# A change to a kernel

A Trainium2 kernel in Tile. Each change is traced through the code before it is run; then its result is given, and at the end why.

## The inputs

The reference program's inputs, by name, type and shape:

~~~text
x: float32 [64, 64, 256]
ctx_1024: float32 [64, 256, 256]
mask_BxS2_bf0: bool [64, 256]
L0_xattn_Wq: float32 [256, 256]
L0_xattn_bq: float32 [256]
L0_xattn_Wk: float32 [256, 256]
L0_xattn_bk: float32 [256]
L0_xattn_Wv: float32 [256, 256]
L0_xattn_bv: float32 [256]
L0_xattn_Wo: float32 [256, 256]
L0_xattn_bo: float32 [256]
L0_attn_Wq: float32 [256, 128]
L0_attn_Wk: float32 [256, 128]
L0_attn_Wg1: float32 [256, 16]
L0_attn_Wg2: float32 [16, 128]
L0_attn_Wv: float32 [256, 256]
L0_attn_Wg: float32 [256, 256]
L0_attn_bg: float32 [256]
L0_attn_Wo: float32 [256, 256]
L0_ffn_shared_gate: float32 [256, 704]
L0_ffn_shared_up: float32 [256, 704]
L0_ffn_shared_down: float32 [704, 256]
L0_ffn_routed_gate: float32 [7, 256, 704]
L0_ffn_routed_up: float32 [7, 256, 704]
L0_ffn_routed_down: float32 [7, 704, 256]
L0_ffn_Wr: float32 [256, 7]
L0_ffn_routing_bias: float32 [7]
~~~

## The kernel

This version passes the check below. Parts that the changes do not touch are left out, as marked.

~~~python
from contextlib import ExitStack
import numpy as np
import concourse.bass as bass
import concourse.tile as tile
from concourse import mybir
from concourse._compat import with_exitstack
F32 = mybir.dt.float32
U8 = mybir.dt.uint8
U32 = mybir.dt.uint32
I32 = mybir.dt.int32
F32R = mybir.dt.float32r
BF16 = mybir.dt.bfloat16
AF = mybir.ActivationFunctionType
ALU = mybir.AluOpType
PSUM = bass.MemoryType.PSUM
DRAM = bass.MemoryType.DRAM
P = 128
D = 256
NB = 64
SQ = 64
SK = 256
H = 16
TB = 512
TQ = 256
NT = 2
HID = 704
TT = 256
NTT = TT // P
NTILE = (2 * NB * SQ + 7 * (TT - 1)) // TT
NL, TL = 2, 2 * P
NU = NB * SQ // TL
SHARED_FIRST = 12
WK = 2 * HID
WCOLS = 2 * WK + 6 * D
WCUT = (0, WK, 2 * WK, WCOLS)
EPS = 1e-5
NEG = -(2.0 ** 127)
_CONST = [
    ("ident", P), ("rope", 3 * SK), ("causal", SK), ("causT", SQ), ("parity", 2), ("iota", 8), ("mean", P), ("head", H),
    ("ltri", P), ("tile_no", 64), ("slot_no", P + 1), ("token", NB * SQ // P),
]
_AT, _W = {}, 0
# ... lines 43 to 45 left out
def _constants():
    p = np.arange(P)
    c = {}
    c["ident"] = np.eye(P)
    inv = (np.float32(1.0) / np.float32(10000.0) ** (np.arange(0, 16, 2, dtype=np.float32) / np.float32(16))).astype(np.float32)
    t = (np.arange(SK, dtype=np.float32)[None, :] * inv[:, None]).astype(np.float32)
    cos, sin = np.cos(t)[(p // 8) % 8], np.sin(t)[(p // 8) % 8]
    c["rope"] = np.concatenate([-sin, cos, sin], 1)
    i = (p % SQ)[:, None]
    j = np.arange(SK)[None, :]
    c["causal"] = np.where(j - i >= SK - SQ + 1, NEG, 0.0)
    c["parity"] = ((p // 8) % 2)[:, None] == np.arange(2)[None, :]
    c["causT"] = c["causal"][0:SQ, P:].T
    c["iota"] = np.broadcast_to(np.arange(8)[None, :], (P, 8))
    c["mean"] = ((p // 8)[:, None] == (p // 8)[None, :]) / 16.0
    c["head"] = ((p // 8)[:, None] == np.arange(H)[None, :]) / 16.0
    c["ltri"] = p[:, None] < p[None, :]
    c["tile_no"] = np.broadcast_to(TT * np.arange(64)[None, :], (P, 64))
    c["slot_no"] = np.concatenate([np.broadcast_to(p[None, :], (P, P)), p[:, None]], 1)
    c["token"] = p[:, None] + P * np.arange(NB * SQ // P)[None, :] - NB * SQ
    main = np.concatenate([np.asarray(c[n], np.float32).reshape(P, w) for n, w in _CONST], 1)
    return np.ascontiguousarray(main)
@with_exitstack
def perceiver_layer(ctx: ExitStack, tc: tile.TileContext, a: dict, out: bass.AP):
    nc = tc.nc
    x = a["x"]
    keep = ctx.enter_context(tc.tile_pool(name="keep", bufs=1))
    def const(pool, name):
        lo, hi = _AT[name]
        t = pool.tile([P, hi - lo], F32, tag=f"c_{name}", name=f"c_{name}")
        nc.sync.dma_start(t, a["const"][:, lo:hi])
        return t
    def rows(pool, name, k=2):
        src = a[name]
        t = pool.tile([P, k, src.shape[1]], F32, tag=f"w_{name}", name=f"w_{name}")
        nc.sync.dma_start(t, src.rearrange("(k p) n -> p k n", p=P))
        return t
    def column(pool, name):
        t = pool.tile([P, 2], F32, tag=f"v_{name}", name=f"v_{name}")
        nc.sync.dma_start(t, a[name])
        return t
    def spread(pool, name):
        n = a[name].shape[0]
        t = pool.tile([P, n], F32, tag=f"s_{name}", name=f"s_{name}")
        nc.sync.dma_start(t, a[name].unsqueeze(0).to_broadcast([P, n]))
        return t
    ident = const(keep, "ident")
    eps = keep.tile([P, 1], F32, tag="eps", name="eps")
    nc.vector.memset(eps, EPS)
    dr = ctx.enter_context(tc.tile_pool(name="dram", bufs=1, space=DRAM))
    xn_d = dr.tile([NB * SQ + P, D], F32, tag="xn_d", name="xn_d")
    xs_d = dr.tile([NB * SQ, D], F32, tag="xs_d", name="xs_d")
    tiles = lambda t, lo, n: t[lo * P : (lo + n) * P, :].rearrange("(t p) d -> p t d", p=P)
    NG = NB * SQ // P
    logit = keep.tile([P, 7, NG], F32, tag="logit", name="logit")
    def split(hi, lo, src, eng):
        nc.scalar.copy(hi, src)
        eng.tensor_sub(lo, src, hi.bitcast(F32))
    half = keep.tile([P, NT], F32, tag="half", name="half")
    nc.vector.memset(half, -0.5)
    def layernorm(xb, xn, sb, nt=NT):
        st = sb.tile([P, NT, 6], F32, tag="ln_st", name="ln_st", bufs=2)
        mv = sb.tile([P, NT, 2], F32, tag="ln_mv", name="ln_mv", bufs=2)
        rs = sb.tile([P, NT], F32, tag="ln_rs", name="ln_rs", bufs=2)
        for t in range(nt):
            nc.vector.bn_stats(st[:, t, :], xb[:, t, :])
            nc.vector.bn_aggr(mv[:, t, :], st[:, t, :])
        nc.vector.tensor_scalar_add(rs[:, 0:nt], mv[:, 0:nt, 1], EPS)
        nc.gpsimd.tensor_tensor(rs[:, 0:nt], rs[:, 0:nt], half[:, 0:nt], ALU.pow)
        for t in range(nt):
            nc.vector.tensor_scalar(
                xn[:, t, :], xb[:, t, :], mv[:, t, 0:1], rs[:, t : t + 1], ALU.subtract, ALU.mult
            )
    la = ctx.enter_context(ExitStack())
    lw = la.enter_context(tc.tile_pool(name="law", bufs=1))
    ls = la.enter_context(tc.tile_pool(name="la", bufs=1))
    lp = la.enter_context(tc.tile_pool(name="lap", bufs=1, space=PSUM))
    ld = la.enter_context(tc.tile_pool(name="ladram", bufs=2, space=DRAM))
    def parts(shape, tag, pool, bufs=1):
        return tuple(
            pool.tile(shape, F32R, tag=f"{tag}_{s}", name=f"{tag}_{s}", bufs=bufs) for s in "hl"
        )
    def weight(name, pool, stage):
        n = a[name].shape[1]
        w = parts([P, 2, n], f"w_{name}", pool)
        t = stage[0].tile([P, 2, D], F32, tag=stage[1], name="w_st", bufs=stage[2])
        nc.sync.dma_start(t[:, :, 0:n], a[name].rearrange("(k p) n -> p k n", p=P))
        split(w[0], w[1], t[:, :, 0:n], nc.vector)
        return w
    def project(pt, w, cols, xT):
        i = 0
        for k in range(2):
            for u, v in ((0, 0), (1, 0), (0, 1)):
                nc.tensor.matmul(pt, w[u][:, k, cols], xT[v][:, k, :], start=(i == 0), stop=(i == 5))
                i += 1
    def project_rows(pt, xT, cols, w):
        i = 0
        for k in range(2):
            for u, v in ((0, 0), (0, 1), (1, 0)):
                nc.tensor.matmul(pt, xT[u][:, k, cols], w[v][:, k, :], start=(i == 0), stop=(i == 5))
                i += 1
    running, now = [], 0
    def spawn(steps, lag=0):
        running.append([now, steps, lag])
    def run_due():
        for r in list(running):
            while r[0] <= now:
                tc.cur_priority += r[2]
                wait = next(r[1], None)
                tc.cur_priority -= r[2]
                if wait is None:
                    running.remove(r)
                    break
                r[0] += wait
    class turns:
        pools, n = [], 0
        @classmethod
        def tile(cls, shape, dt, name):
            cls.n += 1
            pool, tag, bufs = cls.pools[cls.n % len(cls.pools)]
            return pool.tile(shape, dt, tag=tag, name=name, bufs=bufs)
    PM = 1
    LAG, LBANKS = 0, 2
    pace = [PM]
    VB, SB_, CY, CM = 4, 2, 1, 1
    QMUL, OADD = (1, 3, 5, 7), ()
    wl = {}
    done = [0]
    def linear_attention(u):
        one = lambda tag, bufs, shape=(P, TL): ls.tile(list(shape), F32, tag=tag, name=tag, bufs=bufs)
        two = lambda t: t.unsqueeze(1).to_broadcast([P, 2, TL])
        lps = lambda shape: turns.tile(shape, F32, name="l_ps")
        def turned(xn):
            pt = lps([P, 2, TL])
            for k in range(2):
                for t in range(NL):
                    nc.tensor.transpose(
                        pt[:, k, t * P : (t + 1) * P], xn[:, t, k * P : (k + 1) * P], ident
                    )
            return pt
        xn = one("xr", 2, (P, NL, D))
        nc.sync.dma_start(xn, tiles(xs_d, u * NL, NL))
        yield 2
        layernorm(xn, xn, ls, NL)
        yield 2
        xT = parts([P, 2, TL], "xT", ls, 2)
        split(xT[0], xT[1], turned(xn), nc.vector)
        yield 1
        st = one("l_st", 1, (P, 3, TL))
        k, q, g = (st[:, i, :] for i in range(3))
        sd = ld.tile([P, 3 * TL], F32, tag="sd", name="sd")
        pt = lps([P, 2, TL])
        project(pt[:, 0, :], wl["Wk"], slice(0, P), xT)
        project(pt[:, 1, :], wl["g12"], slice(0, P), xT)
        nc.scalar.mul(k, pt[:, 0, :], 8 ** -0.5)
        lt = one("l_t", 1)
        nc.scalar.activation(lt, pt[:, 1, :], AF.Abs)
        nc.vector.tensor_scalar_min(g, pt[:, 1, :], 0.0)
        nc.scalar.activation(lt, lt, AF.Exp, scale=-1.0)
        nc.scalar.activation(lt, lt, AF.Ln, bias=1.0)
        nc.vector.tensor_sub(g, g, lt)
        nc.scalar.activation(g, g, AF.Exp, scale=1.0 / 16.0)
        nc.vector.memset(g.rearrange("p (b s) -> p b s", s=SQ)[:, :, 0:1], 0.0)
        yield 1
        pt = lps([P, TL])
        project(pt, wl["Wq"], slice(0, P), xT)
        nc.scalar.copy(q, pt)
        nc.sync.dma_start(sd, st.rearrange("p i t -> p (i t)"))
        yield 1
        def load(d):
            t = one("l_vb", VB, (P, 3, TL))
            src = sd.rearrange("(h d) t -> h d t", d=8)[:, d, :]
            nc.sync.dma_start(
                t.rearrange("p i t -> p (i t)"), src.unsqueeze(1).to_broadcast([H, 8, 3 * TL])
            )
            return t
        loaded = {i: load(i) for i in range(VB - 1)}
        v = one("l_v", 2, (P, 2, TL))
        pt = lps([P, 2, TL])
        for c in range(2):
            project(pt[:, c, :], wl["Wv"], slice(c * P, (c + 1) * P), xT)
        nc.scalar.copy(v, pt)
        yield 1
        gate = one("l_gate", 2, (P, 2, TL))
        o = one("l_o", 2, (P, 2, TL))
        for d in range(8):
            if d + VB - 1 < 8:
                loaded[d + VB - 1] = load(d + VB - 1)
            t = loaded.pop(d)
            k, q, g = (t[:, i, :] for i in range(3))
            s = one("l_s", SB_, (P, 2, TL))
            nc.vector.tensor_mul(s, v, two(k))
            for c in range(2):
                nc.vector.tensor_tensor_scan(s[:, c, :], g, s[:, c, :], 0.0, ALU.mult, ALU.add)
            if d == 0:
                nc.gpsimd.tensor_mul(o, s, two(q))
            else:
                (nc.vector if d in QMUL else nc.gpsimd).tensor_mul(s, s, two(q))
                (nc.vector if d in OADD else nc.gpsimd).tensor_add(o, o, s)
            if d == 0:
                pt = lps([P, 2, TL])
                for c in range(2):
                    project(pt[:, c, :], wl["Wg"], slice(c * P, (c + 1) * P), xT)
                nc.vector.tensor_tensor(
                    gate, pt, wl["bg"].unsqueeze(2).to_broadcast([P, 2, TL]), ALU.add
                )
            if d == 2:
                nc.scalar.activation(gate, gate, AF.Silu)
            if d % 2 == 1:
                yield 1 + CY
        yield CM
        pt = lps([P, TL])
        for c in range(2):
            nc.tensor.matmul(pt, wl["mean"], o[:, c, :], start=(c == 0), stop=(c == 1))
        nc.vector.tensor_tensor(o, o, two(pt), ALU.subtract)
        sq = one("l_x", 1, (P, 2, TL))
        nc.scalar.activation(sq, o, AF.Square)
        nc.gpsimd.tensor_mul(o, o, gate)
        yield 1
        vt = lps([P, NL, H])
        for t in range(NL):
            for c in range(2):
                nc.tensor.matmul(
                    vt[:, t, :], sq[:, c, t * P : (t + 1) * P], wl["head"], start=(c == 0), stop=(c == 1)
                )
        y, z, w = (one(t, 1, (P, NL, H)) for t in ("n_y", "n_z", "n_w"))
        nc.vector.tensor_scalar_add(z, vt, EPS)
        nc.scalar.activation(y, z, AF.Ln)
        nc.scalar.activation(y, y, AF.Exp, scale=-0.5)
        nc.vector.tensor_mul(w, y, y)
        nc.vector.tensor_mul(w, w, z)
        nc.vector.tensor_scalar(w, w, -0.5, 1.5, ALU.mult, ALU.add)
        nc.vector.tensor_mul(y, y, w)
        ye = one("l_t", 1, (P, NL, P))
        nc.vector.tensor_copy(
            ye.rearrange("p t (h e) -> p t h e", e=8), y.unsqueeze(3).to_broadcast([P, NL, H, 8])
        )
        yield 1
        pt = lps([P, TL])
        for t in range(NL):
            nc.tensor.transpose(pt[:, t * P : (t + 1) * P], ye[:, t, :], ident)
        nc.vector.tensor_tensor(o, o, two(pt), ALU.mult)
        oT = parts([P, 2, TL], "xT", ls, 2)
        split(oT[0], oT[1], o, nc.gpsimd)
        xb = one("xb", 1, (P, NL, D))
        nc.sync.dma_start(xb, tiles(xs_d, u * NL, NL))
        yield 1
        pt = lps([P, NL, D])
        for t in range(NL):
            project_rows(pt[:, t, :], oT, slice(t * P, (t + 1) * P), wl["Wo"])
        nc.vector.tensor_tensor(xb, xb, pt, ALU.add)
        nc.sync.dma_start(tiles(xs_d, u * NL, NL), xb)
        yield 1
        layernorm(xb, xb, ls, NL)
        nc.sync.dma_start(tiles(xn_d, u * NL, NL), xb)
        yield 1
        xT = one("l_x", 1, (P, 2, TL))
        nc.scalar.copy(xT, turned(xb))
        yield 1
        pt = lps([P, NL, 8])
        for t in range(NL):
            for k in range(2):
                nc.tensor.matmul(
                    pt[:, t, 0:7], xT[:, k, t * P : (t + 1) * P], wl["r"][:, k, :],
                    start=(k == 0), stop=(k == 1),
                )
        nc.vector.tensor_tensor(
            logit[:, :, u * NL : (u + 1) * NL].rearrange("p e g -> p g e"), pt[:, :, 0:7],
            wl["rb"].unsqueeze(1).to_broadcast([P, NL, 7]), ALU.mult,
        )
    def load_linear_attention():
        for n in ("Wq", "Wk", "Wv", "Wg", "Wo"):
            wl[n] = weight(f"at_{n}", lw, (ls, "l_o", 2))
        wl["bg"] = column(lw, "at_bg")
        wl["mean"], wl["head"] = const(lw, "mean"), const(lw, "head")
        wl["r"], wl["rb"] = rows(lw, "ff_Wr"), spread(lw, "ff_rb")
        w = wl["g12"] = parts([P, 2, P], "w_g12", lw)
        g1 = ls.tile([16, D], F32, tag="l_o", name="g1", bufs=2)
        g2 = ls.tile([16, P], F32, tag="l_o", name="g2", bufs=2)
        nc.sync.dma_start(g1, a["at_Wg1T"])
        nc.sync.dma_start(g2, a["at_Wg2"])
        pt = turns.tile([P, 2, P], F32, name="g12_ps")
        for k in range(2):
            nc.tensor.matmul(pt[:, k, :], g1[:, k * P : (k + 1) * P], g2, start=True, stop=True)
        split(w[0], w[1], pt, nc.vector)
    units = [0, 0, 0]
    def linear_attention_unit(u):
        for n in linear_attention(u):
            yield n * pace[0]
        units[1] += 1
    def more_linear_attention(ready, pace):
        if units[0] < min(ready, NU) and now >= units[2]:
            spawn(linear_attention_unit(units[0]), LAG)
            units[0] += 1
            units[2] = now + pace
    with ExitStack() as mix:
        cw = mix.enter_context(tc.tile_pool(name="mixw", bufs=1, side="right"))
        sb = mix.enter_context(tc.tile_pool(name="mix", bufs=1, side="right"))
        ps = mix.enter_context(tc.tile_pool(name="mixps", bufs=2, space=PSUM, side="right"))
        dm = mix.enter_context(tc.tile_pool(name="mixdram", bufs=2, space=DRAM))
        EB = 4
        turns.pools = [(lp, "l", 1)]
        BANKS = dict(sc=2, pt=2, av=1, kv=1, q=1)
        def psum(shape, tag, name):
            return ps.tile(shape, F32, tag=tag, name=name, bufs=BANKS[tag])
        def normed_T(xn, tag):
            xT = parts([P, 2, TQ], tag, sb)
            for k in range(2):
                pt = psum([P, TQ], QT, "ln_ps")
                for t in range(TQ // P):
                    nc.tensor.transpose(pt[:, t * P : (t + 1) * P], xn[:, t, k * P : (k + 1) * P], ident)
                split(xT[0][:, k, :], xT[1][:, k, :], pt, nc.vector)
                yield 1
            return xT
        wq = weight("xa_Wq", cw, (sb, "pr", EB))
        bq = column(cw, "xa_bq")
        bk = column(cw, "xa_bk")
        rtab = const(cw, "rope")
        CB, OB = 2, 2
        KS, KG, VS, VG = 13, 1, 2, 0
        V_, G_ = nc.vector, nc.gpsimd
        KADD, KSUB, CSUB = V_, G_, G_
        QT, OT = "q", "q"
        NST = 3
        KA, KC = 96, 98
        kst = [cw.tile([P, 8, SK], F32R, tag=f"kst{i}", name=f"kst{i}") for i in range(NST)]
        qst = [cw.tile([P, 8, 2, SQ], F32R, tag=f"qst{i}", name=f"qst{i}") for i in range(NST)]
        for t in kst:
            nc.gpsimd.memset(t[96:98].bitcast(F32), 1.0)
        ctxs, cTs, vs, kds, qds = {}, {}, {}, {}, {}
        def load_ctx(bp):
            t = sb.tile([P, 2, 2 * SK], F32, tag="ctx", name="ctx")
            nc.sync.dma_start(t, a["ctxT"][bp])
            ctxs[bp] = t
        load_ctx(0)
        wk = weight("xa_Wk", cw, (sb, "pr", EB))
        wv = weight("xa_Wv", cw, (sb, "pr", EB))
        causal = const(cw, "causal")
        parity = const(cw, "parity")
        padT = cw.tile([P, 2, NB], F32, tag="padT", name="padT")
        m8 = sb.tile([NB, SK], U8, tag="pad", name="m8")
        nc.sync.dma_start(m8, a["mask"])
        mf = sb.tile([NB, SK], F32, tag="neg", name="mf", bufs=2)
        nc.vector.tensor_copy(mf, m8)
        pt = psum([P, 2, NB], "kv", "pad_ps")
        for c in range(2):
            nc.tensor.transpose(pt[:, c, :], mf[:, c * P : (c + 1) * P], ident[0:NB, 0:NB])
        nc.vector.tensor_copy(padT, pt)
        open_ = cw.tile([P, NB], F32, tag="open", name="open")
        nc.vector.tensor_scalar(open_, padT[:, 1, :], -1.0, 1.0, ALU.mult, ALU.add)
        nc.vector.tensor_scalar_mul(padT, padT, NEG)
        causT = const(cw, "causT")
        ident_r = cw.tile([P, P], F32R, tag="ident_r", name="ident_r")
        nc.vector.tensor_copy(ident_r, ident)
        def rope(w, b, xT, n, scale, order, dst, tag):
            nt = TQ if tag == "q" else TB
            r = nt // n
            T = sb.tile([P, 2, nt], F32, tag=f"T_{tag}", name="T")
            t2 = sb.tile([P, 2, nt], F32, tag=f"t2_{tag}", name="t2")
            v3 = lambda t: t.rearrange("p (r n) -> p r n", n=n)
            if tag == "q":
                part_of = lambda t, e: v3(t[:, e, :])
            else:
                part_of = lambda t, e: t.rearrange("p b (e t) -> p b e t", e=2)[:, :, e, :]
            for g, (o, d) in enumerate(((SK, T), (0, t2))):
                pt = psum([P, nt], QT if tag == "q" else tag, "qk_ps")
# ... lines 412 to 430 left out
        def queries(g):
            xn = sb.tile([P, TQ // P, D], F32, tag="xn", name="xn")
            nc.sync.dma_start(xn, tiles(x, g * TQ // P, TQ // P))
            yield 2
            layernorm(xn, xn, sb, TQ // P)
            yield 2
            xT = yield from normed_T(xn, "qT")
            qds[g] = dm.tile([3, 2, 16, 8, TQ], F32, tag="qd", name="qd", bufs=3)
            yield from rope(wq, bq, xT, SQ, 0.25, (0, 1, 0), qds[g], "q")
        def keys(bp):
            c = ctxs.pop(bp)
            cT = parts([P, 2, 2 * SK], "ctx", sb, CB)
            cTs[bp] = cT
            for k in range(2):
                split(cT[0][:, k, :], cT[1][:, k, :], c[:, k, :], CSUB)
            if bp + 1 < NB // 2:
                load_ctx(bp + 1)
            yield 2
            kds[bp] = dm.tile([2, 2, 2, 16, 8, SK], F32, tag="kd", name="kd", bufs=2)
            yield from rope(wk, bk, cT, SK, 1.0, (0, 1), kds[bp], "kv")
# ... lines 451 to 463 left out
        NV = 4
        vst = [cw.tile([P, 2, H, 17], F32, tag=f"vst{i}", name=f"vst{i}") for i in range(NV)]
        for t in vst:
            nc.gpsimd.memset(t, 1.0)
        av = ps.tile([P, 2, 2, 2, 2, 32], F32, tag="av", name="av", bufs=1)
# ... lines 469 to 471 left out
        def scores_begin(b):
# ... lines 473 to 481 left out
            if b % 2 == 0:
                qas[0] = sb.tile([KA, 8, 2 * SQ], F32, tag="qa", name="qa", bufs=1)
# ... lines 484 to 491 left out
            if b % 4 == 0:
                pads[0] = sb.tile([P, 4, SK], U8, tag="pad", name="pad")
# ... lines 494 to 497 left out
            neg = sb.tile([P, SK], F32, tag="neg", name="neg", bufs=2)
            nc.vector.scalar_tensor_tensor(neg, pad, NEG, causal, ALU.mult, ALU.min)
            cz = sb.tile([P, SQ], F32R, tag="cz", name="cz", bufs=3)
            nc.scalar.mul(cz, causT, open_[:, b : b + 1])
            mx = sb.tile([P, 8], F32, tag="mx", name="mx", bufs=2)
            negs[b], mxs[b] = (neg, cz), mx
        def maxima(b, g):
# ... lines 505 to 513 left out
            for i in range(2):
                n = 2 * g + i
                junk = sb.tile([P, SK], BF16, tag="junk", name="junk", bufs=2)
# ... lines 517 to 520 left out
        def maxima_rows(b):
            pt = psum([8, P], "sc", "mx_ps")
            nc.tensor.transpose(pt, mxs.pop(b), ident)
            mT = sb.tile([8, 2, P], F32R, tag="mT", name="mT", bufs=1)
            split(mT[:, 0, :], mT[:, 1, :], pt, nc.vector)
            md = dm.tile([2, 8, P], F32, tag="md", name="md")
            nc.sync.dma_start(md.rearrange("s n q -> n s q"), mT.bitcast(F32))
            nc.sync.dma_start(
                qst[b % NST][KA:KC].rearrange("s n h q -> s n (h q)").bitcast(F32), md
            )
        def exponentials(b, half, c2):
# ... lines 532 to 545 left out
            e = sb.tile([P, 4, P], F32, tag="pr", name="pr", bufs=EB)
            nc.scalar.activation(e, pt, AF.Exp, bias=padT[:, c2, b : b + 1])
            exps[b, half, c2] = e
        def values_part(b, half):
            v = vs[b]
            e = [exps.pop((b, half, c2)) for c2 in range(2)]
            for k in range(2):
                for c2 in range(2):
                    for j in range(4):
                        h = 4 * (2 * half + k) + j
                        nc.tensor.matmul(
                            av[32 * j : 32 * j + 17, b % 2, half, :, k, :], v[:, c2, h, :],
                            e[c2][:, h // 2 % 4, SQ * (h % 2) : SQ * (h % 2 + 1)],
                            start=(c2 == 0), stop=(c2 == 1), tile_position=(0, 32 * j),
                        )
        def values_over_sums(b):
            if b % 2 == 0:
                outs[b // 2] = sb.tile([P, 2, 2, SQ], F32, tag="ot", name="ot", bufs=OB)
            qd = sb.tile([P, 8, 32], F32, tag="qd", name="qd", bufs=1)
            nc.vector.transpose(qd.rearrange("p n d -> p (n d)"), av[:, b % 2].rearrange("p i s k q -> p (i s k q)"))
            rc = sb.tile([P, 8], F32, tag="rc", name="rc", bufs=2)
            nc.vector.reciprocal(rc, qd[:, :, 16])
            on = sb.tile([P, 8, 16], F32, tag="on", name="on", bufs=1)
            nc.vector.tensor_tensor(on, qd[:, :, 0:16], rc.unsqueeze(2).to_broadcast([P, 8, 16]), ALU.mult)
            nc.vector.transpose(outs[b // 2][:, :, b % 2, :], on.rearrange("p (i n) d -> p i (n d)", i=2))
        def attention_out(h):
            xb = sb.tile([P, D], F32, tag="xo", name="xo", bufs=2)
# ... lines 573 to 578 left out
            pt = psum([P, D], OT, "o_ps")
            project_rows(pt, on, slice(0, P), wo)
            nc.vector.tensor_tensor(xb, xb, pt, ALU.add)
            nc.sync.dma_start(xs_d[h * P : (h + 1) * P, :], xb)
            done[0] += 1
        def run_all(*steps):
            for f in steps:
                for _ in f:
                    pass
        run_all(queries(0), keys(0), keys(1))
        QS, CO, SB = 20, 8, 3
        S0, QP = 2, 4 * TQ // SQ
        LA_, LP = 48, 32
        wo = weight("xa_Wo", cw, (sb, "pr", EB))
        load_linear_attention()
        bo = spread(cw, "xa_bo")
        bv = column(cw, "xa_bv")
        wos = sb.tile([P, 2, D], F32, tag="pr", name="w_st", bufs=EB)
        nc.sync.dma_start(wos, a["xa_Wo"].rearrange("(k p) n -> p k n", p=P))
        bvb = sb.tile([P, 2, P], F32, tag="pr", name="bvb", bufs=EB)
        nc.vector.tensor_copy(bvb, bv.unsqueeze(2).to_broadcast([P, 2, P]))
        pt = psum([P, D], "kv", "bo_ps")
        for k in range(2):
            nc.tensor.matmul(pt, bvb[:, k, :], wos[:, k, :], start=(k == 0), stop=(k == 1))
        nc.vector.tensor_tensor(bo, bo, pt, ALU.add)
        at = {"q": 1, "k": 2, "v": 0}
        for now in range(-S0, 4 * NB + CO + 5):
            b, g = divmod(now, 4)
            c, k = divmod(now - CO, 4)
            if now >= CO + 2 and k % 2 == 0:
                d, part = (c, 0) if k == 2 else (c - 1, 1)
                if 0 <= d < NB:
                    values_part(d, part)
# ... lines 612 to 617 left out
            if 0 <= b < NB:
                maxima(b, g)
                if g == 3:
                    maxima_rows(b)
            if g == SB and 0 <= b + 1 < NB:
                scores_begin(b + 1)
            while at["v"] < NB // 2 and now >= 8 * at["v"] - VS:
                spawn(values(at["v"]))
                at["v"] += 1
            while at["k"] < NB // 2 and now >= 8 * at["k"] - KS:
                spawn(keys(at["k"]))
                at["k"] += 1
            while at["q"] < NB * SQ // TQ and now >= QP * at["q"] - QS:
                spawn(queries(at["q"]))
                at["q"] += 1
            if now >= LA_:
                more_linear_attention(done[0] // NL, LP)
            run_due()
        while done[0] < NG:
            now += 1
            run_due()
    lp2 = la.enter_context(tc.tile_pool(name="lap2", bufs=1, space=PSUM))
    turns.pools = [(lp, "l", 1), (lp2, "l", LBANKS - 1)]
    pace[0] = 1
    with ExitStack() as moe:
        wp = moe.enter_context(tc.tile_pool(name="moew", bufs=1, side="right"))
        sb = moe.enter_context(tc.tile_pool(name="moe", bufs=2, side="right"))
        ps = moe.enter_context(tc.tile_pool(name="moeps", bufs=2, space=PSUM, side="right"))
        more = {}
        turn_ps = lambda shape, name: turns.tile(shape, F32, name=name) if more else ps.tile(shape, F32, tag="l", name=name, bufs=1)
        def end_linear_attention():
            la.close()
            more["sb"] = moe.enter_context(tc.tile_pool(name="moe2", bufs=2))
            turns.pools = [(ps, "l", 1), (moe.enter_context(tc.tile_pool(name="moe2ps", bufs=1, space=PSUM)), "l", LBANKS)]
        iota = const(wp, "iota")
        ltri = const(wp, "ltri")
        tile_no = const(wp, "tile_no")
        slot_no = const(wp, "slot_no")
        token = const(wp, "token")
        zero = wp.tile([P, D], F32, tag="zero", name="zero")
        nc.vector.memset(zero, 0.0)
        nc.sync.dma_start(xn_d[NB * SQ :, :], zero)
        nc.sync.dma_start(out[NB * SQ :, :], zero)
        NS = NTILE * TT // P
        tokU = wp.tile([P, NS], U32, tag="tokU", name="tokU")
        slot_score = wp.tile([P, NS], F32, tag="slot_score", name="slot_score")
        expI = wp.tile([1, NTILE], I32, tag="expI", name="expI")
        def dispatch():
            one = lambda tag, shape, dt=F32: more["sb"].tile(shape, dt, tag=tag, name=tag, bufs=1)
            f2 = lambda t: t.rearrange("p e g -> p (e g)")
            over_e = lambda t: t.rearrange("p e g -> p g e")
            nc.scalar.activation(logit, logit, AF.Sigmoid)
            iota_b = iota[:, 0:7].unsqueeze(2).to_broadcast([P, 7, NG])
            iota_8 = one("d_iota", [P, 7, NG])
            nc.vector.tensor_scalar_add(iota_8, iota_b, -8.0)
# ... lines 673 to 676 left out
            for c in range(2):
                nc.vector.tensor_reduce(top[:, c, :], over_e(logit), mybir.AxisListType.X, ALU.max)
                nc.vector.tensor_tensor(
                    eq, logit, top[:, c, :].unsqueeze(1).to_broadcast([P, 7, NG]), ALU.is_equal
                )
                nc.vector.scalar_tensor_tensor(eq, eq, -8.0, iota_b, ALU.mult, ALU.add)
                nc.vector.tensor_reduce(idx, over_e(eq), mybir.AxisListType.X, ALU.min)
                nc.vector.tensor_tensor(
                    oh[c], iota_8, idx.unsqueeze(1).to_broadcast([P, 7, NG]), ALU.is_equal
                )
                if c == 0:
                    nc.vector.scalar_tensor_tensor(logit, oh[c], -2.0, logit, ALU.mult, ALU.add)
            yield
            any_ = one("d_any", [P, 7, NG], BF16)
# ... lines 691 to 694 left out
            nc.vector.memset(oneb, 1.0)
            before = turn_ps([P, 7, NG], "d_before")
            nc.tensor.matmul(f2(before), ltb, f2(any_), start=True, stop=True)
            tot_ps = turn_ps([P, 7, NG], "d_tot")
            nc.tensor.matmul(f2(tot_ps), oneb, f2(any_), start=True, stop=True)
            tot = one("d_tots", [P, 7, NG])
            nc.scalar.copy(tot, tot_ps)
            score = one("d_score", [P, 2, NG])
            den = one("d_den", [P, NG])
            nc.vector.tensor_add(den, top[:, 0, :], top[:, 1, :])
            nc.vector.reciprocal(den, den)
            nc.vector.tensor_tensor(score, top, den.unsqueeze(1).to_broadcast([P, 2, NG]), ALU.mult)
            yield
            keep1 = one("d_keep", [P, 7, NG])
            nc.vector.memset(keep1, 1.0)
            nc.vector.memset(keep1[:, :, 0:1], 0.0)
            incl = one("d_incl", [P, 7, NG])
            nc.vector.tensor_tensor_scan(f2(incl), f2(keep1), f2(tot), 0.0, ALU.mult, ALU.add)
            pos = one("d_pos", [P, 7, NG])
            nc.vector.tensor_sub(pos, incl, tot)
            nc.vector.tensor_add(pos, pos, before)
            KT = NB * SQ // TT + 1
# ... lines 717 to 748 left out
            for c in range(2):
                for g in range(0, NG, GC):
                    wide = lambda t, w: t[:, c, g : g + GC].unsqueeze(2).to_broadcast([P, GC, w])
                    no = lambda w: slot_no[:, 0:w].unsqueeze(1).to_broadcast([P, GC, w])
                    at_lo = more["sb"].tile([P, GC, P], F32, tag="d_atlo", name="d_atlo", bufs=2)
                    at_hi = more["sb"].tile([P, GC, NS], F32, tag="d_athi", name="d_athi", bufs=2)
                    row = more["sb"].tile([P, GC, 2, NS], F32, tag="d_row", name="d_row", bufs=2)
# ... lines 756 to 782 left out
        WHI = nc.scalar.copy
        def weights(src):
# ... lines 785 to 788 left out
            for i in range(3):
                n = WCUT[i + 1] - WCUT[i]
                t = sb.tile([P, n], F32, tag=f"w_st{i}", name=f"w_st{i}", bufs=1)
                nc.sync.dma_start(t, src[:, WCUT[i] : WCUT[i + 1]])
                st.append(t)
            def split():
                for i in range(3):
                    n = WCUT[i + 1] - WCUT[i]
                    for j in range(2):
                        s = slice(j * (n // 2), (j + 1) * (n // 2))
                        d = slice(WCUT[i] + s.start, WCUT[i] + s.stop)
                        WHI(hi[:, d], st[i][:, s])
                        nc.vector.tensor_sub(lo[:, d], st[i][:, s], hi[:, d].bitcast(F32))
                        yield
            return hi, lo, split()
        def rows_T(r, nt):
            n = nt * P
            xh = sb.tile([P, 2, TT], F32R, tag="xh", name="xh")
            xl = sb.tile([P, 2, TT], F32R, tag="xl", name="xl")
            for k in range(2):
                pt = turn_ps([P, TT], "x_ps")
                for t in range(nt):
                    nc.tensor.transpose(pt[:, t * P : (t + 1) * P], r[t][:, k * P : (k + 1) * P], ident)
                nc.scalar.copy(xh[:, k, 0:n], pt[:, 0:n])
                nc.vector.tensor_sub(xl[:, k, 0:n], pt[:, 0:n], xh[:, k, 0:n].bitcast(F32))
            return xh, xl
        def hidden(w, x, n):
            (wh, wl), (xh, xl) = w, x
            hh = sb.tile([P, 6, TT], F32R, tag="hh", name="hh")
            hl = sb.tile([P, 5, TT], F32R, tag="hl", name="hl")
            def project(pt, at):
                i = 0
                for k in range(2):
                    o = slice(k * WK + at, k * WK + at + P)
                    for a_, b_ in ((wh, xh), (wl, xh), (wh, xl)):
                        nc.tensor.matmul(
                            pt[:, 0:n], a_[:, o], b_[:, k, 0:n], start=(i == 0), stop=(i == 5)
                        )
                        i += 1
            for c in range(5):
                pgu = ps.tile([P, 2, TT], F32, tag="pg", name="pg", bufs=4)
# ... lines 830 to 832 left out
                h = sb.tile([P, TT], F32, tag="h", name="h")
# ... lines 834 to 838 left out
            pm = ps.tile([P, 2, TT], F32, tag="pg", name="pg", bufs=4)[:, 0, :]
            project(pm, 1280)
            h = sb.tile([P, TT], F32, tag="h", name="h")
# ... lines 842 to 847 left out
        def down(w, h, nt, sink):
            (wh, wl), (hh, hl) = w, h
            for t0 in range(0, nt, 2):
                m = min(2, nt - t0)
                po = ps.tile([P, 2, D], F32, tag="po", name="po", bufs=1)
# ... lines 853 to 863 left out
        def shared_tile(t0, nt):
            r = sb.tile([P, NTT, D], F32, tag="rows", name="rows", bufs=2)
            nc.sync.dma_start(r[:, 0:nt, :], tiles(xn_d, t0, nt))
            def sink(t, m, po):
                xb = sb.tile([P, 2, D], F32, tag="xb", name="xb", bufs=2)
                nc.sync.dma_start(xb[:, 0:m, :], tiles(xs_d, t0 + t, m))
                nc.vector.tensor_tensor(xb[:, 0:m, :], xb[:, 0:m, :], po[:, 0:m, :], ALU.add)
                nc.sync.dma_start(tiles(out, t0 + t, m), xb[:, 0:m, :])
            return [r[:, t, :] for t in range(nt)], sink
        def routed_tile(i):
            r = sb.tile([P, NTT, D], F32, tag="rows", name="rows", bufs=2)
# ... lines 875 to 877 left out
            def sink(t0, m, po):
                y = more["sb"].tile([P, 2, D], F32, tag="y", name="y", bufs=3)
                for t in range(t0, t0 + m):
                    s = i * NTT + t
                    nc.scalar.mul(y[:, t - t0, :], po[:, t - t0, :], slot_score[:, s : s + 1])
                    nc.gpsimd.indirect_dma_start(
                        out=out, out_offset=at(t), in_=y[:, t - t0, :], in_offset=None, compute_op=ALU.add
                    )
            return [r[:, t, :] for t in range(NTT)], sink
        ADV, LPB, RC, RES = 2, 7, 0, 10
# ... lines 888 to 890 left out
        def load_weights(j):
            kind, x, _ = jobs[j]
            if kind == "s":
                return weights(a["ff_shared"])
            e = nc.sync.value_load(expI[0:1, x : x + 1], min_val=0, max_val=6)
            return weights(a["ff_routed"][bass.ds(e, 1)].rearrange("o p f -> p (o f)"))
        def load_rows(j):
            kind, x, _ = jobs[j]
            if kind == "r":
                return routed_tile(x)
            while units[1] * NL < x[0] + x[1] or j >= RES and not more:
                advance(1)
            return shared_tile(*x)
        def advance(n):
            nonlocal now
            for _ in range(n):
                now += 1
                more_linear_attention(NU, LPB)
                run_due()
            if units[1] == NU and not more:
                end_linear_attention()
                side.append(dispatch())
# ... lines 913 to 948 left out
def _laid_out(v):
# ... lines 950 to 954 left out
    def expert(g, u, d):
        n = g.shape[0]
        gu = np.concatenate([g[:, :, :640], u[:, :, :640], u[:, :, 640:], g[:, :, 640:]], 2)
        gu = gu.reshape(n, 2, P, WK).transpose(0, 2, 1, 3).reshape(n, P, 2 * WK)
        d = np.concatenate([d, d[:, 640:]], 1).reshape(n, 6, P, D).transpose(0, 2, 1, 3)
        return np.concatenate([gu, d.reshape(n, P, 6 * D)], 2)
    L = {
# ... lines 962 to 981 left out
def kernel(**inputs):
# ... lines 983 to 986 left out
    for name, t in _laid_out(inputs).items():
        arrays[f"in_{name}"] = t
        aps[name] = nc.dram_tensor(
            f"in_{name}", t.shape, U8 if t.dtype == bool else mybir.dt.from_np(t.dtype), kind="ExternalInput"
        ).ap()
    out = nc.dram_tensor("out_0", (NB * SQ + P, D), F32, kind="ExternalOutput").ap()
# ... lines 993 to 997 left out
~~~

## The check

Each version is built for the chip and then run in the instruction-level simulator with its race detector on. The run must end, and the outputs must be finite and agree with the reference within bounds. A version can fail by a data race, a semaphore race, a deadlock, NaN or inf, wrong values, a read of memory that it has not written, or a refusal by the build. The simulator fills memory that was never written with NaN and refuses most reads of bytes that still belong to an earlier tile. Tile gives a tile its slot at its first write; tiles of one tag take their slots in the order in which the code first writes them, while other ready work may be reordered; a deadlock over slots is found when the kernel is built.

## Change 1, to the kernel above

~~~diff
--- before.py
+++ after.py
@@ -34,9 +34,10 @@
 WCOLS = 2 * WK + 6 * D
 WCUT = (0, WK, 2 * WK, WCOLS)
 EPS = 1e-5
+LOG_EXP = "natural_log_exp_and_others"
 NEG = -(2.0 ** 127)
 _CONST = [
-    ("ident", P), ("rope", 3 * SK), ("causal", SK), ("causT", SQ), ("parity", 2), ("iota", 8), ("mean", P), ("head", H),
+    ("ident", P), ("rope", 3 * SK), ("causal", SK), ("causT", SQ), ("parity", 2), ("iota", 8), ("mean", P),
     ("ltri", P), ("tile_no", 64), ("slot_no", P + 1), ("token", NB * SQ // P),
 ]
 _AT, _W = {}, 0
@@ -58,7 +59,6 @@
     c["causT"] = c["causal"][0:SQ, P:].T
     c["iota"] = np.broadcast_to(np.arange(8)[None, :], (P, 8))
     c["mean"] = ((p // 8)[:, None] == (p // 8)[None, :]) / 16.0
-    c["head"] = ((p // 8)[:, None] == np.arange(H)[None, :]) / 16.0
     c["ltri"] = p[:, None] < p[None, :]
     c["tile_no"] = np.broadcast_to(TT * np.arange(64)[None, :], (P, 64))
     c["slot_no"] = np.concatenate([np.broadcast_to(p[None, :], (P, P)), p[:, None]], 1)
@@ -157,83 +157,98 @@
                     running.remove(r)
                     break
                 r[0] += wait
-    class turns:
-        pools, n = [], 0
-        @classmethod
-        def tile(cls, shape, dt, name):
-            cls.n += 1
-            pool, tag, bufs = cls.pools[cls.n % len(cls.pools)]
-            return pool.tile(shape, dt, tag=tag, name=name, bufs=bufs)
-    PM = 1
-    LAG, LBANKS = 0, 2
+    banks = []
+    turn = [0, 0]
+    def add_bank(pool):
+        banks.append(pool.tile([P, 2, TL], F32, tag="l", name="l", bufs=1))
+    def lane_ps(lane, shape):
+        turn[lane] += 1
+        t = banks[turn[lane] % len(banks)][:, lane, :]
+        n = int(np.prod(shape[1:]))
+        return t[:, 0:n] if len(shape) == 2 else t[:, 0:n].rearrange("p (a b) -> p a b", b=shape[2])
+    add_bank(lp)
+    PM, LAG = 1, 0
     pace = [PM]
-    VB, SB_, CY, CM = 4, 2, 1, 1
+    VB, SB_, CY, CM = 3, 2, 1, 1
     QMUL, OADD = (1, 3, 5, 7), ()
+    after = [False]
     wl = {}
     done = [0]
     def linear_attention(u):
-        one = lambda tag, bufs, shape=(P, TL): ls.tile(list(shape), F32, tag=tag, name=tag, bufs=bufs)
+        lane = u % 2
+        one = lambda tag, shape, bufs=1: ls.tile(shape, F32, tag=f"{tag}{lane}", name=tag, bufs=bufs)
         two = lambda t: t.unsqueeze(1).to_broadcast([P, 2, TL])
-        lps = lambda shape: turns.tile(shape, F32, name="l_ps")
-        def turned(xn):
-            pt = lps([P, 2, TL])
-            for k in range(2):
-                for t in range(NL):
-                    nc.tensor.transpose(
-                        pt[:, k, t * P : (t + 1) * P], xn[:, t, k * P : (k + 1) * P], ident
-                    )
+        lps = lambda shape=[P, TL]: lane_ps(lane, shape)
+        def turned(xn, k):
+            pt = lps()
+            for t in range(NL):
+                nc.tensor.transpose(pt[:, t * P : (t + 1) * P], xn[:, t, k * P : (k + 1) * P], ident)
             return pt
-        xn = one("xr", 2, (P, NL, D))
+        xn = one("x", [P, NL, D])
         nc.sync.dma_start(xn, tiles(xs_d, u * NL, NL))
         yield 2
         layernorm(xn, xn, ls, NL)
         yield 2
-        xT = parts([P, 2, TL], "xT", ls, 2)
-        split(xT[0], xT[1], turned(xn), nc.vector)
+        xT = parts([P, 2, TL], f"xT{lane}", ls)
+        for i in range(2):
+            split(xT[0][:, i, :], xT[1][:, i, :], turned(xn, i), nc.vector)
         yield 1
-        st = one("l_st", 1, (P, 3, TL))
+        st = one("vb", [P, 3, TL], VB)
         k, q, g = (st[:, i, :] for i in range(3))
         sd = ld.tile([P, 3 * TL], F32, tag="sd", name="sd")
-        pt = lps([P, 2, TL])
-        project(pt[:, 0, :], wl["Wk"], slice(0, P), xT)
-        project(pt[:, 1, :], wl["g12"], slice(0, P), xT)
-        nc.scalar.mul(k, pt[:, 0, :], 8 ** -0.5)
-        lt = one("l_t", 1)
-        nc.scalar.activation(lt, pt[:, 1, :], AF.Abs)
-        nc.vector.tensor_scalar_min(g, pt[:, 1, :], 0.0)
-        nc.scalar.activation(lt, lt, AF.Exp, scale=-1.0)
-        nc.scalar.activation(lt, lt, AF.Ln, bias=1.0)
-        nc.vector.tensor_sub(g, g, lt)
-        nc.scalar.activation(g, g, AF.Exp, scale=1.0 / 16.0)
+        pt = lps()
+        project(pt, wl["g12"], slice(0, P), xT)
+        lt = one("t", [P, 2, TL])
+        if after[0]:
+            nc.scalar.preload_act_table_set(LOG_EXP)
+        nc.scalar.activation(lt[:, 0, :], pt, AF.Abs)
+        nc.scalar.activation(lt[:, 1, :], pt, AF.Relu, scale=-1.0)
+        nc.scalar.activation(lt[:, 0, :], lt[:, 0, :], AF.Exp, scale=-1.0)
+        nc.scalar.activation(lt[:, 0, :], lt[:, 0, :], AF.Ln, bias=1.0)
+        nc.gpsimd.tensor_add(lt[:, 0, :], lt[:, 0, :], lt[:, 1, :])
+        nc.scalar.activation(g, lt[:, 0, :], AF.Exp, scale=-1.0 / 16.0)
         nc.vector.memset(g.rearrange("p (b s) -> p b s", s=SQ)[:, :, 0:1], 0.0)
         yield 1
-        pt = lps([P, TL])
+        pt = lps()
+        project(pt, wl["Wk"], slice(0, P), xT)
+        nc.scalar.mul(k, pt, 8 ** -0.5)
+        yield 1
+        pt = lps()
         project(pt, wl["Wq"], slice(0, P), xT)
         nc.scalar.copy(q, pt)
         nc.sync.dma_start(sd, st.rearrange("p i t -> p (i t)"))
         yield 1
         def load(d):
-            t = one("l_vb", VB, (P, 3, TL))
+            t = one("vb", [P, 3, TL], VB)
             src = sd.rearrange("(h d) t -> h d t", d=8)[:, d, :]
             nc.sync.dma_start(
                 t.rearrange("p i t -> p (i t)"), src.unsqueeze(1).to_broadcast([H, 8, 3 * TL])
             )
             return t
         loaded = {i: load(i) for i in range(VB - 1)}
-        v = one("l_v", 2, (P, 2, TL))
-        pt = lps([P, 2, TL])
+        v = one("v", [P, 2, TL])
         for c in range(2):
-            project(pt[:, c, :], wl["Wv"], slice(c * P, (c + 1) * P), xT)
-        nc.scalar.copy(v, pt)
+            pt = lps()
+            project(pt, wl["Wv"], slice(c * P, (c + 1) * P), xT)
+            nc.scalar.copy(v[:, c, :], pt)
         yield 1
-        gate = one("l_gate", 2, (P, 2, TL))
-        o = one("l_o", 2, (P, 2, TL))
+        gate = one("gate", [P, 2, TL])
+        for c in range(2):
+            pt = lps()
+            project(pt, wl["Wg"], slice(c * P, (c + 1) * P), xT)
+            nc.scalar.activation(gate[:, c, :], pt, AF.Silu, bias=wl["bg"][:, c : c + 1])
+        if not after[0]:
+            nc.scalar.preload_act_table_set(LOG_EXP)
+        xb = one("x", [P, NL, D])
+        nc.sync.dma_start(xb, tiles(xs_d, u * NL, NL))
+        yield 1
+        o = one("o", [P, 2, TL])
         for d in range(8):
-            if d + VB - 1 < 8:
-                loaded[d + VB - 1] = load(d + VB - 1)
+            if d > 0 and d + VB - 2 < 8:
+                loaded[d + VB - 2] = load(d + VB - 2)
             t = loaded.pop(d)
             k, q, g = (t[:, i, :] for i in range(3))
-            s = one("l_s", SB_, (P, 2, TL))
+            s = one("s", [P, 2, TL], SB_)
             nc.vector.tensor_mul(s, v, two(k))
             for c in range(2):
                 nc.vector.tensor_tensor_scan(s[:, c, :], g, s[:, c, :], 0.0, ALU.mult, ALU.add)
@@ -242,65 +257,43 @@
             else:
                 (nc.vector if d in QMUL else nc.gpsimd).tensor_mul(s, s, two(q))
                 (nc.vector if d in OADD else nc.gpsimd).tensor_add(o, o, s)
-            if d == 0:
-                pt = lps([P, 2, TL])
-                for c in range(2):
-                    project(pt[:, c, :], wl["Wg"], slice(c * P, (c + 1) * P), xT)
-                nc.vector.tensor_tensor(
-                    gate, pt, wl["bg"].unsqueeze(2).to_broadcast([P, 2, TL]), ALU.add
-                )
-            if d == 2:
-                nc.scalar.activation(gate, gate, AF.Silu)
             if d % 2 == 1:
                 yield 1 + CY
         yield CM
-        pt = lps([P, TL])
-        for c in range(2):
-            nc.tensor.matmul(pt, wl["mean"], o[:, c, :], start=(c == 0), stop=(c == 1))
-        nc.vector.tensor_tensor(o, o, two(pt), ALU.subtract)
-        sq = one("l_x", 1, (P, 2, TL))
+        def mean(x):
+            pt = lps()
+            for c in range(2):
+                nc.tensor.matmul(pt, wl["mean"], x[:, c, :], start=(c == 0), stop=(c == 1))
+            return pt
+        nc.vector.tensor_tensor(o, o, two(mean(o)), ALU.subtract)
+        sq = one("s", [P, 2, TL], SB_)
         nc.scalar.activation(sq, o, AF.Square)
         nc.gpsimd.tensor_mul(o, o, gate)
         yield 1
-        vt = lps([P, NL, H])
+        var = mean(sq)
+        lt = one("t", [P, 2, TL])
+        y, w = lt[:, 0, :], lt[:, 1, :]
+        nc.scalar.activation(y, var, AF.Ln, bias=eps)
+        nc.scalar.activation(y, y, AF.Exp, scale=-0.5)
+        nc.vector.scalar_tensor_tensor(w, y, -0.5, y, ALU.mult, ALU.mult)
+        nc.vector.scalar_tensor_tensor(w, var, EPS, w, ALU.add, ALU.mult)
+        nc.vector.scalar_tensor_tensor(y, w, 1.5, y, ALU.add, ALU.mult)
+        nc.vector.tensor_tensor(o, o, two(y), ALU.mult)
+        oT = parts([P, 2, TL], f"xT{lane}", ls)
+        split(oT[0], oT[1], o, nc.gpsimd)
+        yield 2
         for t in range(NL):
-            for c in range(2):
-                nc.tensor.matmul(
-                    vt[:, t, :], sq[:, c, t * P : (t + 1) * P], wl["head"], start=(c == 0), stop=(c == 1)
-                )
-        y, z, w = (one(t, 1, (P, NL, H)) for t in ("n_y", "n_z", "n_w"))
-        nc.vector.tensor_scalar_add(z, vt, EPS)
-        nc.scalar.activation(y, z, AF.Ln)
-        nc.scalar.activation(y, y, AF.Exp, scale=-0.5)
-        nc.vector.tensor_mul(w, y, y)
-        nc.vector.tensor_mul(w, w, z)
-        nc.vector.tensor_scalar(w, w, -0.5, 1.5, ALU.mult, ALU.add)
-        nc.vector.tensor_mul(y, y, w)
-        ye = one("l_t", 1, (P, NL, P))
-        nc.vector.tensor_copy(
-            ye.rearrange("p t (h e) -> p t h e", e=8), y.unsqueeze(3).to_broadcast([P, NL, H, 8])
-        )
-        yield 1
-        pt = lps([P, TL])
-        for t in range(NL):
-            nc.tensor.transpose(pt[:, t * P : (t + 1) * P], ye[:, t, :], ident)
-        nc.vector.tensor_tensor(o, o, two(pt), ALU.mult)
-        oT = parts([P, 2, TL], "xT", ls, 2)
-        split(oT[0], oT[1], o, nc.gpsimd)
-        xb = one("xb", 1, (P, NL, D))
-        nc.sync.dma_start(xb, tiles(xs_d, u * NL, NL))
-        yield 1
-        pt = lps([P, NL, D])
-        for t in range(NL):
-            project_rows(pt[:, t, :], oT, slice(t * P, (t + 1) * P), wl["Wo"])
-        nc.vector.tensor_tensor(xb, xb, pt, ALU.add)
+            pt = lps([P, D])
+            project_rows(pt, oT, slice(t * P, (t + 1) * P), wl["Wo"])
+            nc.vector.tensor_tensor(xb[:, t, :], xb[:, t, :], pt, ALU.add)
         nc.sync.dma_start(tiles(xs_d, u * NL, NL), xb)
         yield 1
         layernorm(xb, xb, ls, NL)
         nc.sync.dma_start(tiles(xn_d, u * NL, NL), xb)
         yield 1
-        xT = one("l_x", 1, (P, 2, TL))
-        nc.scalar.copy(xT, turned(xb))
+        xT = one("s", [P, 2, TL], SB_)
+        for i in range(2):
+            nc.scalar.copy(xT[:, i, :], turned(xb, i))
         yield 1
         pt = lps([P, NL, 8])
         for t in range(NL):
@@ -315,16 +308,16 @@
         )
     def load_linear_attention():
         for n in ("Wq", "Wk", "Wv", "Wg", "Wo"):
-            wl[n] = weight(f"at_{n}", lw, (ls, "l_o", 2))
+            wl[n] = weight(f"at_{n}", lw, (ls, "s0", SB_))
         wl["bg"] = column(lw, "at_bg")
-        wl["mean"], wl["head"] = const(lw, "mean"), const(lw, "head")
+        wl["mean"] = const(lw, "mean")
         wl["r"], wl["rb"] = rows(lw, "ff_Wr"), spread(lw, "ff_rb")
         w = wl["g12"] = parts([P, 2, P], "w_g12", lw)
-        g1 = ls.tile([16, D], F32, tag="l_o", name="g1", bufs=2)
-        g2 = ls.tile([16, P], F32, tag="l_o", name="g2", bufs=2)
+        g1 = ls.tile([16, D], F32, tag="s0", name="g1", bufs=SB_)
+        g2 = ls.tile([16, P], F32, tag="s0", name="g2", bufs=SB_)
         nc.sync.dma_start(g1, a["at_Wg1T"])
         nc.sync.dma_start(g2, a["at_Wg2"])
-        pt = turns.tile([P, 2, P], F32, name="g12_ps")
+        pt = lane_ps(0, [P, 2, P])
         for k in range(2):
             nc.tensor.matmul(pt[:, k, :], g1[:, k * P : (k + 1) * P], g2, start=True, stop=True)
         split(w[0], w[1], pt, nc.vector)
@@ -334,7 +327,7 @@
             yield n * pace[0]
         units[1] += 1
     def more_linear_attention(ready, pace):
-        if units[0] < min(ready, NU) and now >= units[2]:
+        if units[0] < min(ready, NU, units[1] + 2) and now >= units[2]:
             spawn(linear_attention_unit(units[0]), LAG)
             units[0] += 1
             units[2] = now + pace
@@ -344,7 +337,6 @@
         ps = mix.enter_context(tc.tile_pool(name="mixps", bufs=2, space=PSUM, side="right"))
         dm = mix.enter_context(tc.tile_pool(name="mixdram", bufs=2, space=DRAM))
         EB = 4
-        turns.pools = [(lp, "l", 1)]
         BANKS = dict(sc=2, pt=2, av=1, kv=1, q=1)
         def psum(shape, tag, name):
             return ps.tile(shape, F32, tag=tag, name=name, bufs=BANKS[tag])
@@ -637,18 +629,23 @@
             now += 1
             run_due()
     lp2 = la.enter_context(tc.tile_pool(name="lap2", bufs=1, space=PSUM))
-    turns.pools = [(lp, "l", 1), (lp2, "l", LBANKS - 1)]
+    add_bank(lp2)
+    after[0] = True
     pace[0] = 1
     with ExitStack() as moe:
         wp = moe.enter_context(tc.tile_pool(name="moew", bufs=1, side="right"))
         sb = moe.enter_context(tc.tile_pool(name="moe", bufs=2, side="right"))
         ps = moe.enter_context(tc.tile_pool(name="moeps", bufs=2, space=PSUM, side="right"))
         more = {}
-        turn_ps = lambda shape, name: turns.tile(shape, F32, name=name) if more else ps.tile(shape, F32, tag="l", name=name, bufs=1)
+        free = [(ps, "l")]
+        def turn_ps(shape, name):
+            turn[0] += 1
+            pool, tag = free[turn[0] % len(free)]
+            return pool.tile(shape, F32, tag=tag, name=name, bufs=1)
         def end_linear_attention():
             la.close()
             more["sb"] = moe.enter_context(tc.tile_pool(name="moe2", bufs=2))
-            turns.pools = [(ps, "l", 1), (moe.enter_context(tc.tile_pool(name="moe2ps", bufs=1, space=PSUM)), "l", LBANKS)]
+            free.extend((moe.enter_context(tc.tile_pool(name=f"moeps{i}", bufs=1, space=PSUM)), "l") for i in range(2))
         iota = const(wp, "iota")
         ltri = const(wp, "ltri")
         tile_no = const(wp, "tile_no")
~~~

### Trace

1. Inventory, in diff order.
   - `head` leaves `_CONST` and `_constants`; `LOG_EXP` is added.
   - `turns` becomes `banks`, `turn`, `add_bank` and `lane_ps`: a long-lived PSUM tile `[P, 2, TL]` per pool, one half per lane.
   - `VB` goes from 4 to 3; `after` is new.
   - `linear_attention` gets per-lane tags: `x`, `xT`, `vb`, `t`, `v`, `gate`, `o`, `s`.
   - Gate arithmetic, SiLU placement, the `xb` load, the variance step and the output projection are rewritten.
   - `load_linear_attention` stages through `s0`, and g12 uses `lane_ps(0, ...)`.
   - `more_linear_attention` is capped at `units[1] + 2`.
   - MoE: `add_bank(lp2)`, `after[0] = True`, and `turn_ps` over `free`.

2. Removed names. `wl["head"]` loses its load and its only printed reader, `vt`. `_AT` offsets are used by name through `const`; the code that fills them is left out, in lines 43 to 45. `turns` has no reader left in the printed lines. `H` remains defined.

3. PSUM shapes. `[P, 2, 256]` fp32 is 2048 B, exactly one bank. A lane half is 256 columns. The requests are `[P, TL]` 256, `[P, D]` 256, `[P, 2, P]` 256 and `[P, NL, 8]` 16, so none crosses into the other half. Banks in mix: 1 + (2+2+1+1+1) = 8. In MoE: lp 1, lp2 1, pg 4, po 1, `l` 1 = 8. After `la.close()`: 4 + 1 + 1 + 2 = 8. With NG = 4096/128 = 32, `d_before` is 7·32·4 = 896 B and fits.

4. Two lanes now share a bank. Does lane 1's `start=True` clear lane 0's written bits in mid-group? The Trainium skill says on PSUM that such a matmul clears the bits of the whole bank in the quadrants written, so an interleaving would lose partial sums. `project`, `project_rows` and `mean` contain no `yield`: all matmuls of a group are traced before another generator runs. Both halves belong to one tile, and same-bank accesses within a tensor are tracked by bank. Two TensorE instructions get queue order, so lane 1's first matmul stays behind lane 0's last. The Trainium skill's TensorE page states that matmuls start and end in program order. The shared tile closes this.

5. TensorE writing lane 1 while ScalarE or VectorE reads lane 0 touches one bank at different columns, which the chip would count as a collision. Bank-level dependencies put a semaphore between accesses by two engines in this tensor. It costs time only.

6. Reuse of one half. With one bank, every `lps()` of a lane returns the same bytes. Are earlier readers traced first? g12: Abs and Relu read `pt` before Wk's project. Wv: each `c` is copied before the next. `var` is read by Ln and by `scalar_tensor_tensor(w, var, ...)` before Wo. Each `turned` result is consumed before the next call. No `pt` is read after a later `lps()` of its lane.

7. Lane ownership. Can u+2 enter while u lives? The cap needs `units[1] + 2 > u + 2`, so u+1 units must have finished. Units u and u+1 have the same yields and u is spawned earlier, so u finishes no later and is served first in `running`. For u = 0, 1, 2: unit 2 is spawned only once units[1] is 1. At the end, u = 14 and 15 run, units[1] reaches 16, and `advance` can end.

8. Slots of `vb` (3). First writes run `st`, L0, L1, which fill the slots. d=0 loads nothing. d=1 loads L2 into the slot of `st`, whose last reader is the DMA to `sd`, already traced. d=2 loads L3 after L0's readers; d=6 loads L7; at d=7, d+1 = 8 stops. `pop(d)` always finds its key: 0 and 1 are preloaded, and d+1 is loaded at d from 1. No slot request precedes a holder's remaining readers.

9. Other tags.
   - `x`, 1 slot: `xn` is last read by `turned`, before `xb` is loaded; `xb` ends with the unit.
   - `xT{lane}`, 1 slot: xT is last read in Wg, before oT.
   - `t`: the first `lt` ends at the activation into `g`.
   - `s`, 2 slots: d=7, then `sq`, then xT; the older holder is finished each time.
   - `sd`: each live unit makes its own tile in the DRAM pool.
   - `s0` in setup: each `w_st` is done after its `split`, and g1 and g2 after the g12 matmuls.

   There is no cycle.

10. `xb` is now read from `xs_d` earlier. Its rows were written before the unit became ready (`done[0] // NL`), and only this unit writes them later. The value is the one `xn` read.

11. Gate arithmetic: relu(-x) + ln(1+exp(-|x|)) is minus log-sigmoid; Exp with -1/16 matches the old form. GpSimd's add reads only SBUF. Silu's bias `bg[:, c : c + 1]` is the same column that the broadcast added.

12. Variance. `mean(sq)` sums eight partitions over two chunks, divided by 16, as `head` did, but already spread over each head's partitions. w = -0.5y², then (var+EPS)·w, then (w+1.5)·y is the same Newton step. One PSUM input per VectorE operation is legal. `eps` is written by the memset in `keep`.

13. `preload_act_table_set(LOG_EXP)` is a new call. The skill's ScalarE page names that set as holding exp and ln, with cheap functions in every set, and says that a load is placed before any activation that needs one. Its builder signature is not printed, so nothing is concluded from it.

14. Space. ls was 48 KiB plus small tiles; now per lane 2+4+9+2+2+2+2+4 = 27, so 54 KiB: growth near 5.6 KiB. MoE in bytes, assuming two buffers for hidden hi/lo: weights 69632 + staging 17408 + x 8192 + hh/hl 22528 + h 2048 + rows/xb 8192 = 128000; moew about 3300; keep about 1470; lw 19072; ls 55552. The total is about 207400 against about 212800. It fits on those lines with about 5.4 KB left. The mix total cannot be formed, since `rope`, `exponentials`, `attention_out` and `scores_begin` are partly left out.

15. `turn_ps` tiles are taken in code order from `free`, which is extended once, after `la.close()` released lp and lp2. One pool before that and three after fit the bank count of step 3.

16. Forecast. No certain fault was found. The riskiest new access is the accumulation of two lanes in one bank; it is closed by `t = banks[turn[lane] % len(banks)][:, lane, :]` on one tracked tile together with groups free of `yield`. What remains is a build refusal over mix space or the preload call. A pass is expected.

Verdict before the run: it passes the check (chance of passing: 77 in 100).

### Result

The version passed the check.

## Why change 1 passed

A near version deadlocked:

~~~text
DeadlockException: Deadlock detected!
Tile x_12975 (needed by I-12976, InstDMACopy from kernel.py::188) is waiting for a slot of tag 'x1' of pool 'la' (bufs=1); all of that tag's slots are held by x_12797.
Tile x_13225 (needed by I-13226, InstDMACopy from kernel.py::188) is waiting for a slot of tag 'x0' of pool 'la' (bufs=1); all of that tag's slots are held by x_13043.
If the tiles on a line above must be live at the same time, raise bufs= for their tag or give some of them another tag.
  line 990, in kernel: with tile.TileContext(nc, schedule_with_timeline_sim=True) as tc:
~~~

From that version to this one:

~~~diff
--- before.py
+++ after.py
@@ -328,5 +328,5 @@
         units[1] += 1
     def more_linear_attention(ready, pace):
-        if units[0] < min(ready, NU) and now >= units[2]:
+        if units[0] < min(ready, NU, units[1] + 2) and now >= units[2]:
             spawn(linear_attention_unit(units[0]), LAG)
             units[0] += 1
~~~

The risky place is reuse of a lane: units `u` and `u + 2` share tags that mostly have one slot. `if units[0] < min(ready, NU, units[1] + 2)` keeps it right: `u + 2` is spawned only once `u + 1` units have finished. Units are served in spawn order with equal yields, so `u` is among them.

The near version lacks only that term. Its message shows the `xn` loads of later units waiting for `x1` and `x0`, each with one slot, held by earlier tiles.

The yields explain why this wait never ends. By the code, a unit lasts 25 turns. With `LPB` at 7, `u + 2` starts at turn 14 of `u`. `u` has written `xb` at turn 9 and keeps that slot until turn 24, where `turned(xb, i)` reads it last. `u + 2` writes `xT` at turn 18, but `u` writes `oT`, the same tag, only at turn 20. Tiles of one tag are first written in code order, so `oT` stands behind the new `xT`, which needs the new `xn`, which waits for `xb`, which needs `oT`. The message lists only the `x` waits, so this remaining link is likely. The deadlock is found while building; nothing reaches a chip.

The trace in hindsight. The forecast was right. Step 7 decided it: `units[1] + 2 > u + 2` does give at least `u + 1` finished units, and equal yields make `u` one of them. Step 9's "There is no cycle" holds only with that cap, as the near run shows.



Step 14's assumed two buffers for the hidden weights, the open mix total, and step 13's unknown builder signature rested on left-out or unprinted lines; the pass settles that the build accepts the space and the call. Nothing in the result tests step 5's bank ordering by itself, and no chip run is shown.

To carry over. When tiles move to per-lane tags with one slot, check that the spawn condition keeps a lane's next unit out until the previous one has ended, by comparing the turns at which the two units first write each shared tag.
